# A change to a kernel

A Trainium2 kernel in Tile for eight cores. Each change is traced through the code before it is run; then its result is given, and at the end why.

## The inputs

From the reference program:

~~~python
kernel_name = 'mk_seq_preln_d1_jaxref_r8_81d390'
~~~

The reference program's inputs, by name, type and shape, before any split over the cores:

~~~text
L0_attn_x: bfloat16 [16, 256, 128]
L0_attn_Wq: bfloat16 [128, 128]
L0_attn_Wk: bfloat16 [128, 128]
L0_attn_Wv: bfloat16 [128, 128]
L0_attn_Wo: bfloat16 [128, 128]
L0_ffn_Wg: bfloat16 [128, 8]
L0_ffn_W1: bfloat16 [8, 128, 512]
L0_ffn_b1: bfloat16 [8, 512]
L0_ffn_W2: bfloat16 [8, 512, 128]
L0_ffn_b2: bfloat16 [8, 128]
L0_ffn_Ws1: bfloat16 [128, 512]
L0_ffn_bs1: bfloat16 [512]
L0_ffn_Ws2: bfloat16 [512, 128]
L0_ffn_bs2: bfloat16 [128]
~~~

## The kernel

This version passes the check below.

~~~python
import ml_dtypes
import numpy as np
from concourse import bass, mybir
F32 = mybir.dt.float32
BF = mybir.dt.bfloat16
AF = mybir.ActivationFunctionType
ALU = mybir.AluOpType
AX = mybir.AxisListType
ALL = ("core_a", "core_b", "hbm")
def input_shard_spec():
    return {"L0_attn_x": (ALL, None, None)}
def _consts():
    o = np.arange(128)
    same = (o[:, None] // 8) == (o[None, :] // 8)
    ident = np.eye(128)
    cen = ident - same / 8.0
    keep = o[None, :] % 8 != 7
    last = (o[:, None] % 8 == 7) & same
    cqm = cen * keep
    ckm = (ident - last) * keep
    bs = same & (o[None, :] % 8 == 7)
    tri = o[:, None] <= o[None, :]
    iota = np.broadcast_to(np.repeat(np.arange(1, 65), 8), (128, 512))
    hm = np.stack([(o // 8) % 4 == i for i in range(4)], axis=1)
    ca = np.concatenate([cqm, cen, ckm, ident, bs], axis=1).astype(ml_dtypes.bfloat16)
    cb = np.concatenate([tri, iota], axis=1).astype(ml_dtypes.bfloat16)
    return ca, cb, hm.astype(np.float32)
def kernel(tc, ins, outs):
    with tc.manual_schedule():
        _body(tc, ins, outs)
def _body(tc, ins, outs):
    nc = tc.nc
    x = ins["L0_attn_x"]
    out = outs[0]
    ca_np, cb_np, hm_np = _consts()
    ca_d = nc.inline_tensor(ca_np, name="ca_d")
    cb_d = nc.inline_tensor(cb_np, name="cb_d")
    hm_d = nc.inline_tensor(hm_np, name="hm_d")
    pe, act, dve, pool = nc.tensor, nc.scalar, nc.vector, nc.gpsimd
    with tc.sbuf_pool(name="cst", bufs=1) as cst, tc.sbuf_pool(name="wk", bufs=2) as wk, tc.psum_pool(
        name="ps", bufs=1
    ) as ps:
        x_sb = cst.tile([128, 4, 128], BF, name="x_sb")
        xr = x.rearrange("b (p j) e -> p b j e", j=2)
        wraw = cst.tile([128, 4, 128], BF, name="wraw")
        ca = cst.tile([128, 640], BF, name="ca")
        cb = cst.tile([128, 640], BF, name="cb")
        hm = cst.tile([128, 4], F32, name="hm")
        w1 = cst.tile([128, 8, 512], BF, name="w1")
        w1l = cst.tile([128, 8, 512], BF, name="w1l")
        w2 = cst.tile([128, 8, 4, 128], BF, name="w2")
        ws1 = cst.tile([128, 512], BF, name="ws1")
        ws1l = cst.tile([128, 512], BF, name="ws1l")
        ws2 = cst.tile([128, 4, 128], BF, name="ws2")
        wg = cst.tile([128, 8], BF, name="wg")
        wgl = cst.tile([128, 8], BF, name="wgl")
        b2c = cst.tile([9, 128], BF, name="b2c")
        half = cst.tile([128, 2], F32, name="half")
        ebase = cst.tile([128, 16], F32, name="ebase")
        wz = cst.tile([128, 512], BF, name="wz")
        def rows(ap):
            return ap.partition_broadcast(128)
        W1, Ws1, Wg = ins["L0_ffn_W1"], ins["L0_ffn_Ws1"], ins["L0_ffn_Wg"]
        nc.sync.dma_start(out=x_sb[:, 0:2, :], in_=xr[:, 0])
        act.dma_start(out=wraw[:, 0, :], in_=ins["L0_attn_Wq"][:, :])
        nc.sync.dma_start(out=ca[:], in_=ca_d[:])
        act.dma_start(out=wraw[:, 1, :], in_=ins["L0_attn_Wk"][:, :])
        nc.sync.dma_start(out=hm[:], in_=hm_d[:])
        act.dma_start(out=wraw[:, 2, :], in_=ins["L0_attn_Wv"][:, :])
        nc.sync.dma_start(out=x_sb[:, 2:4, :], in_=xr[:, 1])
        act.dma_start(out=wraw[:, 3, :], in_=ins["L0_attn_Wo"][:, :])
        nc.sync.dma_start(out=cb[:], in_=cb_d[:])
        nc.sync.dma_start(out=wg[:], in_=Wg[:, :])
        nc.sync.dma_start(out=wgl[:], in_=rows(Wg[127, :]))
        nc.sync.dma_start(out=ws1[0:127, :], in_=Ws1[0:127, :])
        nc.sync.dma_start(out=ws1[127:128, :], in_=ins["L0_ffn_bs1"].rearrange("(c f) -> c f", c=1))
        nc.sync.dma_start(out=ws1l[:], in_=rows(Ws1[127, :]))
        nc.sync.dma_start(out=ws2[:], in_=ins["L0_ffn_Ws2"].rearrange("(c f) h -> f c h", f=128))
        nc.sync.dma_start(out=w1[0:127], in_=W1[:, 0:127, :].rearrange("e h f -> h e f"))
        nc.sync.dma_start(out=w1[127:128], in_=ins["L0_ffn_b1"].rearrange("(c e) f -> c e f", c=1))
        nc.sync.dma_start(out=w1l[:], in_=rows(W1[:, 127, :]))
        nc.sync.dma_start(out=b2c[0:8, :], in_=ins["L0_ffn_b2"][:, :])
        nc.sync.dma_start(out=b2c[8:9, :], in_=ins["L0_ffn_bs2"].rearrange("(c h) -> c h", c=1))
        nc.sync.dma_start(out=w2[:], in_=ins["L0_ffn_W2"].rearrange("e (c f) h -> f e c h", f=128))
        cen, ident, bsm = ca[:, 128:256], ca[:, 384:512], ca[:, 512:640]
        tri, iota = cb[:, 0:128], cb[:, 128:640].rearrange("p (c e) -> p c e", e=8)
        def pm(shape, dt=F32):
            return ps.tile(shape, dt, name="pm", tag="pm", bufs=2)
        def sc_tile(shape, name):
            return ps.tile(shape, F32, name=name, tag="sc", bufs=2)
        dve.memset(wz[:], 0.0)
        pool.memset(half[:], -0.5)
        va = [cst.tile([128, 2, 16, 9], BF, name=f"va{b}") for b in range(2)]
        xl2 = [cst.tile([128, 2, 128], BF, name=f"xl2_{b}") for b in range(2)]
        cwb = [cst.tile([128, 2, 9], BF, name=f"cwb{b}") for b in range(2)]
        for b in range(2):
            pool.memset(va[b][:, :, :, 8:9], 1.0)
            pool.memset(xl2[b][:, :, 127:128], 1.0)
            pool.memset(cwb[b][:, :, 8:9], 0.1)
        pool.memset(ebase[:], float(np.e))
        def warm(dst, n, cols=512):
            for _ in range(n):
                pe.matmul(dst[:, 0:cols], wz[:, 0:128], wz[:, 0:cols], start=True, stop=True)
        warmup = sc_tile([128, 1024], "warmup")
        warm(warmup, 8)
        wqk = cst.tile([128, 4, 128], BF, name="wqk")
        wvo = cst.tile([128, 2, 128], BF, name="wvo")
        wqd, wqc, wkc, wkd = (wqk[:, i, :] for i in range(4))
        wvt, wot = wvo[:, 0, :], wvo[:, 1, :]
        def ln_stats(srcs, rs, mv):
            st = wk.tile([128, 2, 6], F32, name="st")
            for j in range(2):
                dve.bn_stats(st[:, j, :], srcs[j])
            for j in range(2):
                dve.bn_aggr(mv[:, j, :], st[:, j, :])
            dve.tensor_scalar_add(rs[:], mv[:, :, 1], 1e-5)
            pool.tensor_tensor(rs[:], rs[:], half[:], op=ALU.pow)
        def ln_apply(dst, src, rs, mv, j):
            dve.tensor_scalar(dst, src, mv[:, j, 0:1], rs[:, j : j + 1], op0=ALU.subtract, op1=ALU.mult)
        QA, KM = {}, {}
        def qkv(b):
            rs = wk.tile([128, 2], F32, name="rs")
            mv = wk.tile([128, 2, 2], F32, name="mv")
            ln_stats([x_sb[:, 2 * b + j, :] for j in range(2)], rs, mv)
            if b == 0:
                pw = pm([128, 4, 128])
                pe.matmul(pw[:, 0:2, :].rearrange("p a b -> p (a b)"), wraw[:, 0, :], ca[:, 0:256], start=True, stop=True)
                pe.matmul(pw[:, 2:4, :].rearrange("p a b -> p (a b)"), wraw[:, 1, :], ca[:, 128:384], start=True, stop=True)
                act.copy(wqk[:], pw[:])
            yield
            xln = wk.tile([128, 2, 128], BF, name="xln")
            pt = pm([128, 256], BF)
            for j in range(2):
                ln_apply(xln[:, j, :], x_sb[:, 2 * b + j, :], rs, mv, j)
                pe.transpose(pt[:, j * 128 : (j + 1) * 128], xln[:, j, :], ident)
            xt = wk.tile([128, 256], BF, name="xt")
            dve.tensor_copy(xt[:], pt[:])
            yield
            pc = pm([128, 2, 256])
            pa = pm([128, 2, 256])
            sq = wk.tile([128, 2, 256], BF, name="sq")
            for i, w in enumerate((wqc, wkc)):
                pe.matmul(pc[:, i, :], w, xt[:], start=True, stop=True)
            for i, w in enumerate((wqd, wkd)):
                pe.matmul(pa[:, i, :], w, xt[:], start=True, stop=False)
                act.activation(sq[:, i, :], pc[:, i, :], AF.Square, scale=float(1 / np.sqrt(7.0)))
                pe.matmul(pa[:, i, :], bsm, sq[:, i, :], start=False, stop=True)
            qa = wk.tile([128, 256], BF, name="qa")
            km = wk.tile([128, 4, 256], BF, name="km")
            QA[b], KM[b] = qa, km
            if b == 0:
                act.copy(qa[:], pa[:, 0, :])
                dve.tensor_scalar_mul(km[:, 0, :], pa[:, 1, :], hm[:, 0:1])
                yield
            else:
                dve.tensor_copy(qa[:], pa[:, 0, :])
                dve.tensor_scalar_mul(km[:, 0, :], pa[:, 1, :], hm[:, 0:1])
            ka = wk.tile([128, 256], BF, name="ka")
            dve.tensor_copy(ka[:], pa[:, 1, :])
            dve.tensor_scalar_mul(km[:, 1, :], ka[:], hm[:, 1:2])
            if b == 0:
                pw2 = pm([128, 2, 128])
                for i in range(2):
                    pe.matmul(pw2[:, i, :], wraw[:, 2 + i, :], ident, start=True, stop=True)
                dve.tensor_copy(wvo[:], pw2[:])
            p = pm([128, 2, 128])
            for j in range(2):
                pe.matmul(p[:, j, :], xt[:, j * 128 : (j + 1) * 128], wvt, start=True, stop=True)
            dve.tensor_copy(va[b][:, :, :, 0:8], p[:].rearrange("p j (h d) -> p j h d", d=8))
            yield
            for i in (2, 3):
                dve.tensor_scalar_mul(km[:, i, :], ka[:], hm[:, i : i + 1])
            yield
        def scores(b, s):
            qa, km = QA[b], KM[b]
            i, rp = divmod(s, 2)
            sc = sc_tile([128, 2, 2, 256], "sc")
            for kc in range(2):
                for r in range(2):
                    lo = 32 * (2 * rp + r)
                    pe.matmul(
                        sc[:, r, kc, :],
                        km[lo : lo + 32, i, kc * 128 : kc * 128 + 128],
                        qa[lo : lo + 32, :],
                        start=True,
                        stop=True,
                    )
            return sc
        def pv_mm(po, pt, b, s):
            i, rp = divmod(s, 2)
            for r in range(2):
                h = 4 * (2 * rp + r) + i
                for qc in range(2):
                    for kc in range(2):
                        pe.matmul(
                            po[:, qc, h, :],
                            pt[:, r, kc, qc * 128 : qc * 128 + 128],
                            va[b][:, kc, h, :],
                            start=kc == 0,
                            stop=kc == 1,
                        )
        def advance(gens, n=1):
            for _ in range(n):
                while gens:
                    try:
                        next(gens[0])
                        break
                    except StopIteration:
                        gens.pop(0)
        SC = {}
        def attn(b, gens, pace):
            pob = ps.tile([128, 1024], F32, name="pob", tag="py")
            po = pob[:, 0:288].rearrange("p (q h d) -> p q h d", q=2, d=9)
            for s in range(8):
                g = 8 * b + s
                pt = wk.tile([128, 2, 2, 256], BF, name="pt", bufs=3)
                act.activation(pt[:], SC.pop(g)[:], AF.Exp, scale=0.125)
                if g + 2 < 16:
                    SC[g + 2] = scores((g + 2) // 8, (g + 2) % 8)
                pv_mm(po, pt, b, s)
                warm(pob[:, 512:1024], 1)
                advance(gens, pace[s])
            return po
        def norm(b, po):
            rc = wk.tile([128, 2, 16], F32, name="rc")
            dve.reciprocal(rc[:], po[:, :, :, 8])
            on = wk.tile([128, 2, 16, 8], BF, name="on")
            dve.tensor_tensor(
                on[:], po[:, :, :, 0:8], rc[:].unsqueeze(3).to_broadcast([128, 2, 16, 8]), op=ALU.mult
            )
            return on
        XRES, XT2, XG, GT, CWT = {}, {}, {}, {}, {}
        def route(b, on):
            pt = pm([128, 256], BF)
            for j in range(2):
                pe.transpose(pt[:, j * 128 : (j + 1) * 128], on[:, j].rearrange("p h d -> p (h d)"), ident)
            ot = wk.tile([128, 256], BF, name="ot")
            dve.tensor_copy(ot[:], pt[:])
            yield
            p = pm([128, 2, 128])
            for j in range(2):
                pe.matmul(p[:, j, :], ot[:, j * 128 : (j + 1) * 128], wot, start=True, stop=True)
            xres = cst.tile([128, 2, 128], F32, name=f"xres{b}")
            XRES[b] = xres
            dve.tensor_tensor(xres[:], p[:], x_sb[:, 2 * b : 2 * b + 2, :], op=ALU.add)
            rs = wk.tile([128, 2], F32, name="rs")
            mv = wk.tile([128, 2, 2], F32, name="mv")
            ln_stats([xres[:, j, :] for j in range(2)], rs, mv)
            yield
            pt = pm([128, 256], BF)
            for j in range(2):
                ln_apply(xl2[b][:, j, 0:127], xres[:, j, 0:127], rs, mv, j)
                pe.transpose(pt[:, j * 128 : (j + 1) * 128], xl2[b][:, j, :], ident)
            xt2 = cst.tile([128, 256], BF, name=f"xt2{b}")
            XT2[b] = xt2
            dve.tensor_copy(xt2[:], pt[:])
            yield
            pl = pm([128, 2, 8])
            for t in range(2):
                pe.matmul(pl[:, t, :], xt2[:, t * 128 : (t + 1) * 128], wg[:], start=True, stop=True)
            lg = wk.tile([128, 2, 8], F32, name="lg")
            dve.tensor_copy(lg[:], pl[:])
            mx = wk.tile([128, 2, 8], F32, name="mx")
            for t in range(2):
                dve.max(mx[:, t, :], lg[:, t, :])
            mk = wk.tile([128, 2, 8], BF, name="mk")
            dve.tensor_tensor(mk[:], lg[:], mx[:, :, 1:2].to_broadcast([128, 2, 8]), op=ALU.is_ge)
            ex = wk.tile([128, 2, 8], F32, name="ex")
            dve.tensor_tensor(ex[:], lg[:], mx[:, :, 0:1].to_broadcast([128, 2, 8]), op=ALU.subtract)
            pool.tensor_tensor(
                ex[:].rearrange("p j e -> p (j e)"), ebase[:], ex[:].rearrange("p j e -> p (j e)"), op=ALU.pow
            )
            yield
            pp = pm([128, 2, 8])
            pe.matmul(
                pp[:].rearrange("p j e -> p (j e)"), tri, mk[:].rearrange("p j e -> p (j e)"), start=True, stop=True
            )
            sl = wk.tile([128, 2, 8], BF, name="sl")
            dve.tensor_tensor(sl[:], pp[:], mk[:], op=ALU.mult)
            g = cst.tile([128, 2, 64, 8], BF, name=f"g{b}")
            xg = cst.tile([128, 8, 2, 64], BF, name=f"xg{b}")
            XG[b] = xg
            for j in range(2):
                dve.tensor_tensor(
                    g[:, j], iota, sl[:, j, :].unsqueeze(1).to_broadcast([128, 64, 8]), op=ALU.is_equal
                )
            yield
            pgs = []
            for j in range(2):
                pg = pm([128, 64, 8])
                pe.matmul(
                    pg[:].rearrange("p c e -> p (c e)"), xl2[b][:, j, :], g[:, j].rearrange("p c e -> p (c e)"), start=True, stop=True
                )
                pgs.append(pg)
            for j in range(2):
                dve.tensor_copy(xg[:, :, j, :], pgs[j][:].rearrange("p c e -> p e c"))
            yield
            zs = wk.tile([128, 2, 2], F32, name="zs")
            dve.reduce_sum(zs[:, :, 0], ex[:], axis=AX.X)
            dve.tensor_tensor(ex[:], ex[:], mk[:], op=ALU.mult)
            dve.reduce_sum(zs[:, :, 1], ex[:], axis=AX.X)
            den = wk.tile([128, 2], F32, name="den")
            dve.scalar_tensor_tensor(den[:], zs[:, :, 0], 1e-9, zs[:, :, 1], op0=ALU.mult, op1=ALU.add)
            dve.reciprocal(den[:], den[:])
            cw = cwb[b]
            dve.tensor_tensor(cw[:, :, 0:8], ex[:], den[:].unsqueeze(2).to_broadcast([128, 2, 8]), op=ALU.mult)
            gw = cst.tile([128, 2, 64, 8], BF, name=f"gw{b}")
            for j in range(2):
                dve.tensor_tensor(
                    gw[:, j], g[:, j], cw[:, j, 0:8].unsqueeze(1).to_broadcast([128, 64, 8]), op=ALU.mult
                )
            yield
            ptr = pm([128, 8, 128], BF)
            for e in range(8):
                for j in range(2):
                    pe.transpose(ptr[64 * j : 64 * j + 64, e, :], gw[:, j, :, e], ident)
            gt = cst.tile([128, 8, 128], BF, name=f"gt{b}")
            GT[b] = gt
            dve.tensor_copy(gt[:], ptr[:])
            pct = pm([9, 2, 128], BF)
            for j in range(2):
                pe.transpose(pct[:, j, :], cw[:, j, :], ident)
            cwt = cst.tile([9, 2, 128], BF, name=f"cwt{b}")
            CWT[b] = cwt
            dve.tensor_copy(cwt[:], pct[:])
            yield
        MINE = [cst.tile([128, 2, 128], BF, name=f"mine{b}") for b in range(2)]
        def moe(b):
            xt2, xg = XT2[b], XG[b]
            acs = wk.tile([128, 4, 256], BF, name="acs")
            phs = {}
            def fc1(ep):
                ph = sc_tile([128, 2, 4, 128], "ph")
                for k in range(2):
                    for c in range(4):
                        pe.matmul(
                            ph[:, k, c, :],
                            w1[:, 2 * ep + k, c * 128 : c * 128 + 128],
                            xg[:, 2 * ep + k].rearrange("p j c -> p (j c)"),
                            start=True,
                            stop=True,
                        )
                phs[ep] = ph
            ph = sc_tile([128, 4, 256], "ph")
            for c in range(4):
                pe.matmul(ph[:, c, :], ws1[:, c * 128 : c * 128 + 128], xt2[:], start=True, stop=True)
            act.activation(acs[:], ph[:], AF.Silu)
            yield
            fc1(0)
            py = ps.tile([128, 8, 128], F32, name="py", tag="py")
            ysb = wk.tile([128, 8, 128], BF, name="ysb")
            for ep in range(4):
                a = wk.tile([128, 2, 4, 128], BF, name="act", bufs=3)
                act.activation(a[:], phs.pop(ep)[:], AF.Silu)
                if ep < 3:
                    fc1(ep + 1)
                yield
                for k in range(2):
                    e = 2 * ep + k
                    for c in range(4):
                        pe.matmul(py[:, e, :], a[:, k, c, :], w2[:, e, c, :], start=c == 0, stop=c == 3)
                dve.tensor_copy(ysb[:, 2 * ep : 2 * ep + 2, :], py[:, 2 * ep : 2 * ep + 2, :])
                yield
            gt, cwt = GT[b], CWT[b]
            pj = [pm([128, 128]) for j in range(2)]
            for j in range(2):
                pe.matmul(pj[j][:], cwt[:, j, :], b2c[:], start=True, stop=False)
                for c in range(4):
                    pe.matmul(pj[j][:], acs[:, c, j * 128 : j * 128 + 128], ws2[:, c, :], start=False, stop=False)
            for e in range(8):
                for j in range(2):
                    pe.matmul(
                        pj[j][:], gt[64 * j : 64 * j + 64, e, :], ysb[64 * j : 64 * j + 64, e, :], start=False, stop=e == 7
                    )
            for j in range(2):
                dve.tensor_tensor(MINE[b][:, j, :], pj[j][:], XRES[b][:, j, :], op=ALU.add)
            yield
        def prep():
            dve.tensor_tensor(wg[:], wg[:], wgl[:], op=ALU.subtract)
            dve.tensor_tensor(ws1[0:127, :], ws1[0:127, :], ws1l[0:127, :], op=ALU.subtract)
            dve.tensor_scalar_mul(ws2[:], ws2[:], 0.1)
            yield
            for e in range(0, 8, 2):
                dve.tensor_tensor(w1[0:127, e : e + 2, :], w1[0:127, e : e + 2, :], w1l[0:127, e : e + 2, :], op=ALU.subtract)
                yield
        q0 = qkv(0)
        for _ in range(4):
            next(q0)
        SC[0] = scores(0, 0)
        SC[1] = scores(0, 1)
        po0 = attn(0, [q0, qkv(1), prep()], [1, 1, 2, 2, 2, 2, 2, 2])
        on0 = norm(0, po0)
        po1 = attn(1, [route(0, on0)], [1] * 8)
        on1 = norm(1, po1)
        m0, r1, m1 = moe(0), route(1, on1), moe(1)
        advance([m0], 2)
        for _ in range(8):
            advance([r1])
            advance([m0])
        for _ in m0:
            pass
        for _ in r1:
            pass
        every = [cst.tile([128, 8, 256], BF, name=f"every{b}") for b in range(2)]
        outr = out.rearrange("(r b) (p j) e -> b p r (j e)", b=2, j=2)
        for _ in m1:
            pass
        with tc.collective(replica_groups=[list(range(8))], shared_outs=[e[:] for e in every], sems=2) as cc:
            for b in range(2):
                inc = cc.remote_dma_broadcast_einops(
                    every[b][:], MINE[b][:].rearrange("p j e -> p (j e)"), remote_sem=cc.sems[b], repeat="R p f -> S p R f"
                )
                cc.wait_inc(cc.sems[b], inc, acquire=[every[b][:]])
        for b in range(2):
            nc.sync.dma_start(out=outr[b], in_=every[b][:])
~~~

## The check

Each version is built for the chip and then run in the instruction-level simulator with its race detector on. The run must end, and the outputs must be finite and agree with the reference within bounds. A version can fail by a data race, a semaphore race, a deadlock, NaN or inf, wrong values, a read of memory that it has not written, or a refusal by the build. The simulator fills memory that was never written with NaN and refuses most reads of bytes that still belong to an earlier tile. Tile gives a tile its slot at its first write; tiles of one tag take their slots in the order in which the code first writes them, while other ready work may be reordered; a deadlock over slots is found when the kernel is built.

## Change 1, to the kernel above

~~~diff
--- before.py
+++ after.py
@@ -21,7 +21,7 @@
     bs = same & (o[None, :] % 8 == 7)
     tri = o[:, None] <= o[None, :]
     iota = np.broadcast_to(np.repeat(np.arange(1, 65), 8), (128, 512))
-    hm = np.stack([(o // 8) % 4 == i for i in range(4)], axis=1)
+    hm = np.stack([o // 8 == i for i in range(16)], axis=1)
     ca = np.concatenate([cqm, cen, ckm, ident, bs], axis=1).astype(ml_dtypes.bfloat16)
     cb = np.concatenate([tri, iota], axis=1).astype(ml_dtypes.bfloat16)
     return ca, cb, hm.astype(np.float32)
@@ -45,7 +45,7 @@
         wraw = cst.tile([128, 4, 128], BF, name="wraw")
         ca = cst.tile([128, 640], BF, name="ca")
         cb = cst.tile([128, 640], BF, name="cb")
-        hm = cst.tile([128, 4], F32, name="hm")
+        hm = cst.tile([128, 16], F32, name="hm")
         w1 = cst.tile([128, 8, 512], BF, name="w1")
         w1l = cst.tile([128, 8, 512], BF, name="w1l")
         w2 = cst.tile([128, 8, 4, 128], BF, name="w2")
@@ -75,13 +75,13 @@
         nc.sync.dma_start(out=ws1[0:127, :], in_=Ws1[0:127, :])
         nc.sync.dma_start(out=ws1[127:128, :], in_=ins["L0_ffn_bs1"].rearrange("(c f) -> c f", c=1))
         nc.sync.dma_start(out=ws1l[:], in_=rows(Ws1[127, :]))
-        nc.sync.dma_start(out=ws2[:], in_=ins["L0_ffn_Ws2"].rearrange("(c f) h -> f c h", f=128))
+        nc.sync.dma_start(out=ws2[:], in_=ins["L0_ffn_Ws2"].rearrange("(f c) h -> f c h", c=4))
         nc.sync.dma_start(out=w1[0:127], in_=W1[:, 0:127, :].rearrange("e h f -> h e f"))
         nc.sync.dma_start(out=w1[127:128], in_=ins["L0_ffn_b1"].rearrange("(c e) f -> c e f", c=1))
         nc.sync.dma_start(out=w1l[:], in_=rows(W1[:, 127, :]))
         nc.sync.dma_start(out=b2c[0:8, :], in_=ins["L0_ffn_b2"][:, :])
         nc.sync.dma_start(out=b2c[8:9, :], in_=ins["L0_ffn_bs2"].rearrange("(c h) -> c h", c=1))
-        nc.sync.dma_start(out=w2[:], in_=ins["L0_ffn_W2"].rearrange("e (c f) h -> f e c h", f=128))
+        nc.sync.dma_start(out=w2[:], in_=ins["L0_ffn_W2"].rearrange("e (f c) h -> f e c h", c=4))
         cen, ident, bsm = ca[:, 128:256], ca[:, 384:512], ca[:, 512:640]
         tri, iota = cb[:, 0:128], cb[:, 128:640].rearrange("p (c e) -> p c e", e=8)
         def pm(shape, dt=F32):
@@ -135,61 +135,68 @@
                 pe.transpose(pt[:, j * 128 : (j + 1) * 128], xln[:, j, :], ident)
             xt = wk.tile([128, 256], BF, name="xt")
             dve.tensor_copy(xt[:], pt[:])
-            yield
-            pc = pm([128, 2, 256])
-            pa = pm([128, 2, 256])
-            sq = wk.tile([128, 2, 256], BF, name="sq")
-            for i, w in enumerate((wqc, wkc)):
-                pe.matmul(pc[:, i, :], w, xt[:], start=True, stop=True)
-            for i, w in enumerate((wqd, wkd)):
-                pe.matmul(pa[:, i, :], w, xt[:], start=True, stop=False)
-                act.activation(sq[:, i, :], pc[:, i, :], AF.Square, scale=float(1 / np.sqrt(7.0)))
-                pe.matmul(pa[:, i, :], bsm, sq[:, i, :], start=False, stop=True)
-            qa = wk.tile([128, 256], BF, name="qa")
-            km = wk.tile([128, 4, 256], BF, name="km")
-            QA[b], KM[b] = qa, km
-            if b == 0:
-                act.copy(qa[:], pa[:, 0, :])
-                dve.tensor_scalar_mul(km[:, 0, :], pa[:, 1, :], hm[:, 0:1])
-                yield
-            else:
-                dve.tensor_copy(qa[:], pa[:, 0, :])
-                dve.tensor_scalar_mul(km[:, 0, :], pa[:, 1, :], hm[:, 0:1])
-            ka = wk.tile([128, 256], BF, name="ka")
-            dve.tensor_copy(ka[:], pa[:, 1, :])
-            dve.tensor_scalar_mul(km[:, 1, :], ka[:], hm[:, 1:2])
             if b == 0:
                 pw2 = pm([128, 2, 128])
                 for i in range(2):
                     pe.matmul(pw2[:, i, :], wraw[:, 2 + i, :], ident, start=True, stop=True)
-                dve.tensor_copy(wvo[:], pw2[:])
+                act.copy(wvo[:], pw2[:])
+            yield
+            pc = pm([128, 2, 256])
+            if b == 0:
+                pab = ps.tile([128, 2, 512], F32, name="pab", tag="py")
+                pa = [pab[:, i, 0:256] for i in range(2)]
+            else:
+                pat = pm([128, 2, 256])
+                pa = [pat[:, i, :] for i in range(2)]
+            sq = wk.tile([128, 2, 256], BF, name="sq")
+            for i, w in enumerate((wqc, wkc)):
+                pe.matmul(pc[:, i, :], w, xt[:], start=True, stop=True)
+            for i in range(2):
+                act.activation(sq[:, i, :], pc[:, i, :], AF.Square, scale=float(1 / np.sqrt(7.0)))
+            pe.matmul(pa[0], wqd, xt[:], start=True, stop=False)
+            if b == 0:
+                pe.matmul(pa[1], wkd, xt[:], start=True, stop=False)
+            pe.matmul(pa[0], bsm, sq[:, 0, :], start=False, stop=True)
+            if b == 1:
+                pe.matmul(pa[1], wkd, xt[:], start=True, stop=False)
+            pe.matmul(pa[1], bsm, sq[:, 1, :], start=False, stop=True)
+            qa = wk.tile([128, 256], BF, name="qa")
+            km = wk.tile([128, 16, 256], BF, name="km")
+            ka = wk.tile([128, 256], BF, name="ka")
+            QA[b], KM[b] = qa, km
+            def mask(eng, h, src):
+                eng.tensor_scalar_mul(km[:, h, :], src, hm[:, h : h + 1])
+            if b == 0:
+                act.copy(qa[:], pa[0])
+                mask(dve, 0, pa[1])
+                mask(dve, 1, pa[1])
+                dve.tensor_copy(ka[:], pa[1])
+            else:
+                dve.tensor_copy(qa[:], pa[0])
+                dve.tensor_copy(ka[:], pa[1])
+                mask(dve, 0, ka[:])
+                mask(dve, 1, ka[:])
+            for h in range(6, 16):
+                mask(pool, h, ka[:])
+            for h in (2, 3, 4, 5):
+                mask(dve, h, ka[:])
+            yield
             p = pm([128, 2, 128])
             for j in range(2):
                 pe.matmul(p[:, j, :], xt[:, j * 128 : (j + 1) * 128], wvt, start=True, stop=True)
             dve.tensor_copy(va[b][:, :, :, 0:8], p[:].rearrange("p j (h d) -> p j h d", d=8))
             yield
-            for i in (2, 3):
-                dve.tensor_scalar_mul(km[:, i, :], ka[:], hm[:, i : i + 1])
-            yield
         def scores(b, s):
-            qa, km = QA[b], KM[b]
-            i, rp = divmod(s, 2)
             sc = sc_tile([128, 2, 2, 256], "sc")
-            for kc in range(2):
-                for r in range(2):
-                    lo = 32 * (2 * rp + r)
+            for r in range(2):
+                for kc in range(2):
                     pe.matmul(
-                        sc[:, r, kc, :],
-                        km[lo : lo + 32, i, kc * 128 : kc * 128 + 128],
-                        qa[lo : lo + 32, :],
-                        start=True,
-                        stop=True,
+                        sc[:, r, kc, :], KM[b][:, 2 * s + r, kc * 128 : kc * 128 + 128], QA[b][:], start=True, stop=True
                     )
             return sc
         def pv_mm(po, pt, b, s):
-            i, rp = divmod(s, 2)
             for r in range(2):
-                h = 4 * (2 * rp + r) + i
+                h = 2 * s + r
                 for qc in range(2):
                     for kc in range(2):
                         pe.matmul(
@@ -218,7 +225,6 @@
                 if g + 2 < 16:
                     SC[g + 2] = scores((g + 2) // 8, (g + 2) % 8)
                 pv_mm(po, pt, b, s)
-                warm(pob[:, 512:1024], 1)
                 advance(gens, pace[s])
             return po
         def norm(b, po):
@@ -335,7 +341,7 @@
                     for c in range(4):
                         pe.matmul(
                             ph[:, k, c, :],
-                            w1[:, 2 * ep + k, c * 128 : c * 128 + 128],
+                            w1[:, 2 * ep + k, :].rearrange("p (f c) -> p c f", c=4)[:, c, :],
                             xg[:, 2 * ep + k].rearrange("p j c -> p (j c)"),
                             start=True,
                             stop=True,
@@ -343,7 +349,7 @@
                 phs[ep] = ph
             ph = sc_tile([128, 4, 256], "ph")
             for c in range(4):
-                pe.matmul(ph[:, c, :], ws1[:, c * 128 : c * 128 + 128], xt2[:], start=True, stop=True)
+                pe.matmul(ph[:, c, :], ws1[:].rearrange("p (f c) -> p c f", c=4)[:, c, :], xt2[:], start=True, stop=True)
             act.activation(acs[:], ph[:], AF.Silu)
             yield
             fc1(0)
@@ -384,11 +390,13 @@
                 dve.tensor_tensor(w1[0:127, e : e + 2, :], w1[0:127, e : e + 2, :], w1l[0:127, e : e + 2, :], op=ALU.subtract)
                 yield
         q0 = qkv(0)
-        for _ in range(4):
+        for _ in range(3):
             next(q0)
         SC[0] = scores(0, 0)
         SC[1] = scores(0, 1)
-        po0 = attn(0, [q0, qkv(1), prep()], [1, 1, 2, 2, 2, 2, 2, 2])
+        for _ in q0:
+            pass
+        po0 = attn(0, [qkv(1), prep()], [1, 1, 1, 1, 1, 1, 2, 2])
         on0 = norm(0, po0)
         po1 = attn(1, [route(0, on0)], [1] * 8)
         on1 = norm(1, po1)
~~~

### Trace

1. Hunks in order.
- `_consts`: `hm` goes from 4 columns (`(o // 8) % 4 == i`) to 16 (`o // 8 == i`); tile `hm` becomes [128, 16] F32.
- DMAs of `ws2` and `w2`: hidden index is split `(f c)` with c=4 instead of `(c f)`.
- `qkv`: `pw2`/`wvo` move up and the copy moves from VectorE to ScalarE; `pa` for b=0 becomes `pab` on tag "py"; matmul order changes; `km` becomes [128, 16, 256]; masks are split between dve and pool; one yield fewer.
- `scores`/`pv_mm`: full 128-row contraction, h = 2s + r.
- `attn`: `warm` into `pob[:, 512:1024]` removed.
- `fc1` and the shared expert: stationary operand strided by 4.
- Driver: three `next(q0)`, then q0 drained after the first scores; new pace.

2. `hm`: `np.stack` of 16 vectors on axis 1 gives [128, 16], the tile's shape, and `hm[:, h : h + 1]` for h = 0..15 stays inside. Head h owns partitions 8h..8h+7. The old code had h = 4·quad + i at partition 32·quad + 8i, again 8h. Same layout.

3. Hidden split. Does every use of the 512 hidden units agree? `w2[f, e, c, :]` now holds row 4f+c. `w1[:, 2 * ep + k, :].rearrange("p (f c) -> p c f", c=4)[:, c, :]` picks columns 4f+c for f = 0..127, so `ph[f, k, c]` is unit 4f+c, and `a[:, k, c, :]` against `w2[:, e, c, :]` contracts matching units. At c=3, f=127 the index is 511, the last column. `ws1` and `ws2` follow the same split, with `acs[:, c]` between them. The biases sit in row 127 of `w1` and `ws1`, so the same view permutes them. `prep` scales and subtracts elementwise over whole rows, indifferent to the split. The stationary step of 4 bf16 elements stays in the partition's row and is an ordinary free-dimension step; the Trainium skill's fast-weight-load range for column steps also covers it.

4. PSUM room. "pm" is two one-bank slots, "sc" two of 4 KiB, "py" one of 4 KiB: 2+4+2 = 8 banks. `pab` [128, 2, 512] F32 is 4 KiB, equal to `pob` and `py`. No growth. In SBUF `km` rises from 2 to 8 KiB per slot, +12 KiB over two slots; constants are about 66 KiB and the work pool about 45 KiB, far below roughly 208 KiB.

5. Slots of "pm", called A and B. b=0: `pw` A, `pt` B, `pw2` A, `pc` B, `p` A. `pw2` waits for `act.copy(wqk[:], pw[:])`, issued earlier. `pc` waits for the `xt` copy, issued earlier. `p` waits for `act.copy(wvo[:], pw2[:])`, also earlier on ScalarE than the Squares. b=1: `pt` B (after the b=0 Squares), `pc` A (after the `va[0]` copy), `pat` B (after `xt`), `p` A (after the b=1 Squares). Every slot's release lies earlier in the code than its next first write, so no cycle appears. The first writes come in that same order.

6. "py": `pab` is first written in q0's third segment; its readers are `act.copy(qa[:], pa[0])`, two masks and the `ka` copy, all in that segment. `pob` is first written by `pv_mm` for s=0, emitted later. `po0` is last read by `norm(0, po0)`, emitted before attn(1)'s first PV. One slot suffices.

7. Accumulation bits. The Trainium skill's PSUM page says a `first_mm` clears the bits of its whole 2 KiB bank over the written quadrants. Could `start=True` on `pa[1]` spoil an open `pa[0]`? For b=0, both groups are open together, but `pab[:, 0, 0:256]` starts at byte 0 and `pab[:, 1, 0:256]` at byte 2048: separate banks. For b=1, `pat` is one bank, and there the order is wqd start, `bsm` on `pa[0]` stop, then wkd start, `bsm` on `pa[1]` stop; the first group is closed before the second clears. Data of `pa[0]` survives, because only bits are cleared. The `if b == 1` placement closes this suspicion.

8. Bank sharing between engines. For b=0, ScalarE reads bank 0 of `pab` while VectorE reads bank 1. For b=1, VectorE alone reads `pat`, and its copies come after the matmuls, ordered by Tile's dependency on the bank. ScalarE reads `pc` in another bank than `pa`. In `scores`, `sc[:, r]` is 512 fp32, one bank per r, with both kc matmuls single complete groups.

9. Masks on pool: `mask(pool, h, ka[:])` reads `ka`, `hm` and writes `km`, all SBUF, so the rule that GpSimd has no PSUM access holds; the masks that take `pa[1]` name dve. `ka` is written by `dve.tensor_copy` just before. Heads: 0, 1 by dve, 6..15 by pool, 2..5 by dve: all 16, once each. Pool's next work is the `pow` of qkv(1), which waits behind these masks and for dve's write of `rs`; dve waits for the `pow` of `rs`, and the masks need `ka` and `hm`, already issued. No loop of waits. Rounding: pa → bf16 → times 0 or 1 gives the same bf16 as masking pa directly.

10. Driver counts. q0 yields after `wqk`, after `xt`/`pw2`, after the masks, after `va`. Three `next` calls set `QA[0]`, `KM[0]`; `scores(0, 0)` uses heads 0, 1 and `scores(0, 1)` heads 2, 3, all emitted. The drain writes `va[0]` before `pv_mm`. In attn(0), s=0..3 run qkv(1) to its fourth yield; s=4 exhausts it and runs the first part of prep; s=5 runs e=0; s=6 runs e=2 and 4; s=7 runs e=6 and then exhausts prep. `scores(1, 0)` comes at s=6, and `KM[1]` was set at s=2. `wg` and `w1` are ready before route(0) and moe.

11. Score values: `KM[b][:, 2 * s + r, ...]` against `QA[b][:]` contracts 128 partitions, and the zeros outside 8h..8h+7 leave head h. `qa` is written on all partitions, so zero times finite stays zero. `pv_mm` uses the same h for `va[b][:, kc, h, :]` and `po[:, qc, h, :]`; s = 0..7 with r = 0, 1 covers 0..15, so the 288 columns are all written.

12. Removed `warm`: its target `pob[:, 512:1024]` has no reader, and `po` covers columns 0..287 only. `km`, `qa` and `ka` have two slots for two batches, so no reuse arises.

13. Weighing: no fault was found. The riskiest new access is the interleaved accumulation into `pa`, closed by `pa = [pab[:, i, 0:256] for i in range(2)]` for b=0 and by the delayed wkd start for b=1. The remaining doubt lies in whether the builder takes a per-partition `tensor_scalar_mul` on GpSimd, and nothing in view forbids it. The forecast is that this version will pass.

Verdict before the run: it passes the check (chance of passing: 91 in 100).

### Result

The version passed the check.

## Why change 1 passed

A near version read memory that it had not written, or went out of bounds:

~~~text
concourse.bass_interp.WorkerFailure: Worker process crashed during simulation: 1 (exit code 1), 2 (exit code 1), 3 (exit code 1), 4 (exit code 1), 5 (exit code 1), 6 (exit code 1), 7 (exit code 1), 8 (exit code 1)
Worker 1 raised RuntimeError: Attempt to read data for sbuf tensor km_208 (id: 40) accessed memory that's uninitialized
(The other workers' errors are in this exception's `raised`, and on stderr.)
~~~

From that version to this one:

~~~diff
--- before.py
+++ after.py
@@ -152,9 +152,13 @@
             for i, w in enumerate((wqc, wkc)):
                 pe.matmul(pc[:, i, :], w, xt[:], start=True, stop=True)
-            for i, w in enumerate((wqd, wkd)):
-                pe.matmul(pa[i], w, xt[:], start=True, stop=False)
+            for i in range(2):
                 act.activation(sq[:, i, :], pc[:, i, :], AF.Square, scale=float(1 / np.sqrt(7.0)))
-            for i in range(2):
-                pe.matmul(pa[i], bsm, sq[:, i, :], start=False, stop=True)
+            pe.matmul(pa[0], wqd, xt[:], start=True, stop=False)
+            if b == 0:
+                pe.matmul(pa[1], wkd, xt[:], start=True, stop=False)
+            pe.matmul(pa[0], bsm, sq[:, 0, :], start=False, stop=True)
+            if b == 1:
+                pe.matmul(pa[1], wkd, xt[:], start=True, stop=False)
+            pe.matmul(pa[1], bsm, sq[:, 1, :], start=False, stop=True)
             qa = wk.tile([128, 256], BF, name="qa")
             km = wk.tile([128, 16, 256], BF, name="km")
@@ -167,5 +171,4 @@
                 mask(dve, 0, pa[1])
                 mask(dve, 1, pa[1])
-                yield
                 dve.tensor_copy(ka[:], pa[1])
             else:
@@ -176,15 +179,11 @@
             for h in range(6, 16):
                 mask(pool, h, ka[:])
-            mask(dve, 2, ka[:])
-            mask(dve, 3, ka[:])
-            if b == 1:
-                yield
+            for h in (2, 3, 4, 5):
+                mask(dve, h, ka[:])
+            yield
             p = pm([128, 2, 128])
             for j in range(2):
                 pe.matmul(p[:, j, :], xt[:, j * 128 : (j + 1) * 128], wvt, start=True, stop=True)
             dve.tensor_copy(va[b][:, :, :, 0:8], p[:].rearrange("p j (h d) -> p j h d", d=8))
-            yield
-            for h in (4, 5):
-                mask(dve, h, ka[:])
             yield
         def scores(b, s):
@@ -396,5 +395,7 @@
         SC[0] = scores(0, 0)
         SC[1] = scores(0, 1)
-        po0 = attn(0, [q0, qkv(1), prep()], [1, 1, 2, 2, 2, 2, 2, 2])
+        for _ in q0:
+            pass
+        po0 = attn(0, [qkv(1), prep()], [1, 1, 1, 1, 1, 1, 2, 2])
         on0 = norm(0, po0)
         po1 = attn(1, [route(0, on0)], [1] * 8)
~~~

The easiest break is a head slice of `km` read before any mask writes it. `scores(0, 0)` reads heads 0 and 1, and `scores(0, 1)` heads 2 and 3. Both are emitted after three `next(q0)`. The third segment now runs through `for h in range(6, 16):` and `for h in (2, 3, 4, 5):` before its `yield`, so all 16 slices have an earlier writer.

The near version had a `yield` straight after `mask(dve, 1, pa[1])`. Its diff leaves the three `next` calls alone, so only heads 0 and 1 were written when `scores(0, 1)` was emitted. Heads 4 and 5 came later still, after the `va` copy, although `scores(0, 2)` is emitted before the first `advance` in `attn`. The message reports `km_208` uninitialized; in code order the first such read is that of `scores(0, 1)` on heads 2 and 3, since heads 0 and 1 were written. The rule, that unwritten memory may as a rule not be read, comes from the check and the message.

The first hunk also removes a second hazard, which that run does not report: for b=1 both `start=True` matmuls hit the single bank of `pat` before the first group closed. By the Trainium skill's PSUM page this clears the open group's bits, so its later add overwrites.

On a chip. No chip run of this version is shown, and a pass in the simulator leaves that open.

The trace in hindsight. Steps 9 and 10 decided it: heads 0, 1, then 6..15, then 2..5 make 16, all emitted by the third `next(q0)`. Step 7 closed the other real risk, the shared bank for b=1. Recounting the pace, the "pm" order and the 8 banks gives the trace's figures. The pass settles the open doubt of step 13: the build takes `tensor_scalar_mul` on GpSimd with a per-partition scalar.

To carry over. When a generator's yields move and its driver's `next` count is fixed, list which slices each segment writes and compare them with every read emitted between the calls. Where two accumulation groups share a bank and quadrant and both use `start=True`, check also that the first closes before the second starts.
